# A change to a kernel

A Trainium2 kernel in raw Bass. Each change is traced through the code before it is run; then its result is given, and at the end why.

## The inputs

From the reference program:

~~~python
kernel_name = 'mk_decoder_preln_d2_seqx_r8_85d0f6'
~~~

The reference program's inputs, by name, type and shape:

~~~text
x: float32 [4, 256, 256]
ctx_512: float32 [4, 256, 64]
mask_SxS2_bk1: bool [256, 256]
mask_BxS2_bf0: bool [4, 256]
L0_attn_Wq: float32 [3, 256, 256]
L0_attn_Wk: float32 [3, 256, 256]
L0_attn_Wv: float32 [3, 256, 256]
L0_attn_fc_w: float32 [256, 256]
L0_attn_fc_b: float32 [256]
L0_xattn_W_k: float32 [64, 64]
L0_xattn_b_k: float32 [64]
L0_xattn_ln_gamma: float32 [256]
L0_xattn_ln_beta: float32 [256]
L0_ffn_W_up: float32 [16, 448, 256]
L0_ffn_W_gate: float32 [16, 448, 256]
L0_ffn_W_down: float32 [16, 256, 448]
L0_ffn_gate_inp: float32 [16, 256]
L1_attn_Wq: float32 [256, 256]
L1_attn_Wk: float32 [256, 256]
L1_attn_Wv: float32 [256, 256]
L1_attn_Wb: float32 [256, 16]
L1_attn_bb: float32 [16]
L1_attn_Wo: float32 [256, 256]
L1_xattn_Wq: float32 [64, 64]
L1_xattn_bq: float32 [64]
L1_xattn_Wk: float32 [64, 64]
L1_xattn_bk: float32 [64]
L1_ffn_gate_w: float32 [256, 64]
L1_ffn_gate_proj: float32 [64, 256, 96]
L1_ffn_up_proj: float32 [64, 256, 96]
L1_ffn_down_proj: float32 [64, 96, 256]
~~~

## The kernel

This version passes the check below. Parts that the changes do not touch are left out, as marked.

~~~python
from contextlib import ExitStack
import numpy as np
import concourse.bass as bass
from concourse import mybir
F32 = mybir.dt.float32
F32R = mybir.dt.float32r
BF16 = mybir.dt.bfloat16
F16 = mybir.dt.float16
I32 = mybir.dt.int32
U8 = mybir.dt.uint8
ALU = mybir.AluOpType
ACT = mybir.ActivationFunctionType
AX = mybir.AxisListType
P = 128
B, S, C = 4, 256, 256
TOKENS = B * S
TILES = TOKENS // P
TPB = S // P
KC = C // P
# ... lines 20 to 46 left out
    def link(instruction):
        count[0] += 1
        instruction.then_inc(semaphore, 1)
        engine.wait_ge(semaphore, count[0])
# ... lines 51 to 55 left out
        link(dve.scalar_tensor_tensor(out=t, in0=out, scalar=-0.5, in1=out, op0=ALU.mult, op1=ALU.mult))
        link(dve.tensor_tensor(t, t, v, ALU.mult))
        link(dve.scalar_tensor_tensor(out=out, in0=t, scalar=1.5, in1=out, op0=ALU.add, op1=ALU.mult))
def split_matmul(pe, out, stationary, moving, start, stop):
    for n, (a, b) in enumerate(PASSES):
        last = pe.matmul(out, stationary[a], moving[b], start=start and n == 0, stop=stop and n == 2,
                         skip_group_check=True)
    return last
def prologue(nc, k, io, norm):
    sem = lambda name: stage_semaphore(nc, k, name)
    with ExitStack() as own:
# ... lines 67 to 79 left out
        KVT, KV, QX, KX, M_, G_ = range(6)
# ... lines 81 to 83 left out
        with nc.Block() as block:
# ... lines 85 to 97 left out
            def _(pool):
                pool.memset(k.ident[:], 0.0).then_inc(ident_set, 1)
# ... lines 100 to 103 left out
            def _(pe):
                pe.wait_ge(loaded_ctx, 16 * 7)
                pe.wait_ge(ones_set, 1)
                for n, (kind, i) in enumerate(jobs):
                    bank = k.ps[:, n % 8, :]
# ... lines 109 to 135 left out
            def _(act):
                for n, (kind, i) in enumerate(jobs):
                    bank = k.ps[:, n % 8, :]
                    act.wait_ge(product, n + 1)
                    if kind in (KVT, QX, KX):
                        out = {KVT: k.kv_t, QX: q_x, KX: k_x}[kind]
                        act.activation(out[:, i * 512:(i + 1) * 512], bank[0:DC, :], ACT.Copy).then_inc(high_out, 1)
                    elif kind == KV:
                        act.activation(k.kv[:].rearrange("p t d -> p (t d)"), bank, ACT.Copy).then_inc(high_out, 1)
# ... lines 145 to 152 left out
            def _(dve):
# ... lines 154 to 157 left out
                for n in splits:
                    kind, i = jobs[n]
                    dve.wait_ge(high_out, n + 1)
                    half = k.m_ if kind == M_ else k.g_
                    dve.scalar_tensor_tensor(
# ... lines 163 to 165 left out
                        op0=ALU.mult, op1=ALU.subtract).then_inc(low_out, 1)
                norm.split_low(dve)
def norm_tensors(nc, k, scope, whole=True):
    k.norms += 1
    k.xn = scope.enter_context(nc.sbuf_tensor(f"xn_{k.norms}", [P, TILES, C], F32))
    k.xt = [scope.enter_context(nc.sbuf_tensor(f"xt{s}_{k.norms}", [P, KC, TOKENS], F32R)) for s in range(2)]
    k.xt_whole = scope.enter_context(nc.sbuf_tensor(f"xt_whole_{k.norms}", [P, KC, TOKENS], F32)) if whole else None
class LayerNorm:
    def __init__(self, nc, k, name):
        sem = lambda what: stage_semaphore(nc, k, f"{name}_{what}")
        self.k = k
        self.stats, self.step, self.normed = sem("stats"), sem("step"), sem("normed")
        self.turned, self.high_out, self.low_out = sem("turned"), sem("high"), sem("low")
    def normalise(self, dve, arrivals=None):
        k, stats, normed = self.k, self.stats, self.normed
        st, mv, rstd, t = k.ln_stats, k.ln_mv, k.ln_rstd, k.ln_t
        link = make_link(dve, self.step)
# ... lines 183 to 192 left out
        for i in range(TILES):
            dve.tensor_scalar(k.xn[:, i, :], k.x[:, i, :], mv[:, i, 0:1], rstd[:, i:i + 1],
                              ALU.subtract, ALU.mult).then_inc(normed, 1)
    def split_low(self, dve):
        k, high_out, low_out = self.k, self.high_out, self.low_out
        for i in range(TILES):
            dve.wait_ge(high_out, i + 1)
            dve.tensor_tensor(k.xt[1][:, :, i * P:(i + 1) * P],
                              k.ps[:, i % 4, 0:KC * P].rearrange("p (a c) -> p a c", a=KC),
                              k.xt[0][:, :, i * P:(i + 1) * P].bitcast(F32), ALU.subtract).then_inc(low_out, 1)
# ... lines 203 to 219 left out
class Router:
    def __init__(self, nc, k, name, weights, experts):
        self.k, self.weights, self.experts = k, weights, experts
    def multiply(self, pe, norm):
        k, gate_w = self.k, self.weights.gate_w
        pe.wait_ge(self.weights.gate_in, 16)
        for t in range(TILES):
            pe.wait_ge(norm.high_out, t + 1)
            for c in range(KC):
                last = pe.matmul(k.ps[:, 6, t * self.experts:(t + 1) * self.experts],
                                 k.xt_whole[:, c, t * P:(t + 1) * P], gate_w[:, c, :], start=c == 0, stop=c == KC - 1,
                                 skip_group_check=True)
# ... lines 232 to 264 left out
def attention0(nc, k, io):
    sem = lambda what: stage_semaphore(nc, k, f"a0_{what}")
    with ExitStack() as own:
# ... lines 268 to 279 left out
        scored, maxed, exped, e_high, e_low = sem("scored"), sem("maxed"), sem("exped"), sem("e_high"), sem("e_low")
        valued, v_done, summed, added, step = sem("valued"), sem("v_done"), sem("summed"), sem("added"), sem("step")
        y_jobs = [(h, m, half) for h in range(AH) for m in range(KC) for half in range(2)]
        its = [(b, h) for b in range(B) for h in range(AH)]
        with nc.Block() as block:
            @block.sync
            def _(sp):
                sp.dma_start(fcb[:], io["a0_fcb"].rearrange("(a n) -> a n", a=1).broadcast_to([P, C])).then_inc(bias_in, 16)
# ... lines 288 to 294 left out
            def _(pe):
# ... lines 296 to 304 left out
                def attend(n):
# ... lines 306 to 308 left out
                    if h == 0 and b >= 2:
                        pe.wait_ge(added, b - 1)
# ... lines 311 to 319 left out
                for n, (b, h) in enumerate(its):
# ... lines 321 to 329 left out
                    last.then_inc(scored, 1)
# ... lines 331 to 364 left out
            def _(dve):
# ... lines 366 to 371 left out
                def add(b):
# ... lines 373 to 376 left out
                    dve.tensor_tensor(xb, k.ps[:, b % 2, :].rearrange("p (t c) -> p t c", t=TPB), xb, ALU.add)\
                       .then_inc(added, 1)
                def maxima(n):
                    dve.wait_ge(scored, n + 1)
# ... lines 381 to 406 left out
def cross0(nc, k, io, weights):
    sem = lambda what: stage_semaphore(nc, k, f"x0_{what}")
    with ExitStack() as own:
# ... lines 410 to 419 left out
        sim_product, stats, step, ready, exped, added = (sem("sim_product"), sem("stats"), sem("step"), sem("ready"),
                                                         sem("exped"), sem("added"))
        scaled, scores_product, scores_out = sem("scaled"), sem("scores_product"), sem("scores_out")
        scale = float(C) ** -0.5
        with nc.Block() as block:
            @block.sync
            def _(sp):
                for tile, row in ((gamma, io["x0_gamma"]), (beta, io["x0_beta"])):
                    sp.dma_start(tile[:], row.rearrange("(a n) -> a n", a=1).broadcast_to([P, S])).then_inc(loaded, 16)
                weights.fetch_first(sp)
                sp.wait_ge(scores_out, B)
# ... lines 431 to 470 left out
            def _(dve):
# ... lines 472 to 484 left out
                for t in range(TILES):
                    dve.scalar_tensor_tensor(out=sim[:, t, :], in0=k.ps[:, 4 + t // TPB, (t % TPB) * S:(t % TPB + 1) * S],
                                             scalar=k.ln_mv[:, t, 0:1], in1=gamma[:], op0=ALU.subtract, op1=ALU.mult)\
                        .then_inc(scaled, 1)
                for t in range(TILES):
                    dve.wait_ge(scaled, t + 1)
# ... lines 491 to 493 left out
                for t in range(TILES):
                    dve.wait_ge(exped, t + 1)
                    link(dve.reciprocal(rden[:, t:t + 1], den[:, t:t + 1]))
                    dve.scalar_tensor_tensor(out=k.x[:, t, :], in0=sim[:, t, :], scalar=rden[:, t:t + 1],
                                             in1=k.x[:, t, :], op0=ALU.mult, op1=ALU.add).then_inc(added, 1)
                dve.wait_ge(added, TILES)
def top_weights(dve, link, k, logits, r, chosen, width, top, wait_exp, signal_exp):
    for t in range(TILES):
        last = dve.max(r.top8[:, t, :], logits[:, t, 0:width])
# ... lines 503 to 510 left out
        last = dve.match_replace(chosen[:, t, :], r.top8[:, t, :], logits[:, t, :], -r.least)
# ... lines 512 to 525 left out
SLOTS = P
# ... lines 527 to 529 left out
ROW = C + E0
# ... lines 531 to 536 left out
class Experts0Tables:
    def __init__(self, nc, k, io, own):
        sem = lambda what: stage_semaphore(nc, k, f"e0_{what}")
# ... lines 540 to 542 left out
        self.before = tmp("before", [P, P], BF16)
# ... lines 544 to 556 left out
        self.rows = nc.dram_tensor("e0_rows", (TOKENS + SLOTS, ROW), F32, kind="Internal").ap()
# ... lines 558 to 575 left out
        down, at = self.sources[2][pair], 2 * KC * H0
# ... lines 577 to 604 left out
    def write_rows(self, sp, norm):
        k = self.k
        sp.wait_ge(self.const_set, 14)
        sp.dma_start(self.rows[TOKENS:TOKENS + SLOTS, :], self.zero[:]).then_inc(self.rows_out, 16)
# ... lines 609 to 611 left out
        sp.dma_start(self.rows[0:TOKENS, 0:C].rearrange("(t p) c -> p t c", p=P), k.xn[:]).then_inc(self.rows_out, 16)
        sp.wait_ge(self.rows_out, 16 * 2)
        sp.wait_ge(self.total_out, 16 * 2)
def experts0(nc, k, io, tables):
    sem = lambda what: stage_semaphore(nc, k, f"e0_{what}")
    with ExitStack() as own:
# ... lines 618 to 650 left out
        step, shifted, exped, w_ready = sem("step"), sem("shifted"), sem("exped"), sem("w_ready")
# ... lines 652 to 657 left out
        down_done, scaled = sem("down_done"), sem("scaled")
        scattered = k.ctx.enter_context(nc.semaphore("e0_scattered"))
        with nc.Block() as block:
# ... lines 661 to 683 left out
            def _(pool):
# ... lines 685 to 692 left out
                def scatter(b):
                    pool.wait_ge(scaled, b + 1)
# ... lines 695 to 707 left out
            def _(pe):
# ... lines 709 to 755 left out
                def down(b):
                    pe.wait_ge(ht_out, b + 1)
                    if b >= 1:
                        pe.wait_ge(scaled, b)
# ... lines 760 to 783 left out
            def _(act):
# ... lines 785 to 797 left out
                def scale(b):
# ... lines 799 to 802 left out
                    act.activation(y[:, b % 2, :], k.ps[:, 4, 0:C], ACT.Copy, scale=wcol[:, b:b + 1])\
                       .then_inc(scaled, 1)
# ... lines 805 to 814 left out
            def _(dve):
# ... lines 816 to 836 left out
                dve.tensor_tensor(wt[:], wt[:], wsum[:].rearrange("p (t a) -> p t a", a=1).broadcast_to([P, TILES, E0]),
                                  ALU.mult).then_inc(w_ready, 1)
# ... lines 839 to 863 left out
                def places(b):
                    some = slice(b, b + CHUNK0)
# ... lines 866 to 908 left out
HN, HD = 16, 16
BLOCK = 32
SLOT = 64
# ... lines 912 to 915 left out
BLOCKS1 = S // BLOCK
LQ, LK, RK = range(3)
KK, QK = range(2)
def attention1(nc, k, io):
    sem = lambda what: stage_semaphore(nc, k, f"a1_{what}")
    with ExitStack() as own:
# ... lines 922 to 926 left out
        et_qk = [tmp(f"et1{j}", [P, HN, E1COLS], F32) for j in range(2)]
        third = lambda j, n: et_qk[j][:].rearrange("p h c -> p (h c)")[:, n * TILES * HN * HD:(n + 1) * TILES * HN * HD]
        v = third(1, 0).rearrange("p (t g i d) -> p t g i d", t=TILES, g=4, i=HN // 4)
        turned = [[half.rearrange("p (x i s) -> p x i s", x=2, i=2) for half in (region[:, 0:2 * 2 * S], region[:, 2 * 2 * S:])]
# ... lines 931 to 937 stand in the diff
                for a, part in enumerate((0, 1, 0) if m == RK else (0, 0, 1)):
                    for i in range(2):
                        first = SLOT * i + HD * a
# ... lines 941 to 957 stand in the diff
            sem("o_product"), sem("o_ready"), sem("den_ready"), sem("den_turned"), sem("den_out"), sem("wo_product"),
            sem("added"))
        diag_out, scaled, u_zeroed = sem("diag_out"), sem("scaled"), sem("u_zeroed")
        identb = tmp("identb", [P, P], BF16)
# ... lines 962 to 965 left out
        inv = inv_pad[:, 0:BLOCK, :]
        eye = tmp("eye", [P, BLOCK // 2, BLOCK // 2], F32)
        with ExitStack() as first:
# ... lines 969 to 977 left out
            def fetch(sp, norm):
# ... lines 979 to 984 left out
                sp.dma_start(bb[:], io["a1_bb"].rearrange("(a n) -> a n", a=1).broadcast_to([P, HN])).then_inc(w_in, 16)
# ... lines 986 to 989 left out
            def prepare(pool, norm):
# ... lines 991 to 994 left out
                pool.memset(inv, 0.0).then_inc(const_set, 1)
# ... lines 996 to 1097 left out
        dg = tmp("dg", [P, 4, HN // 4, TPB, BLOCK], F32)
        blk_pad = tmp("blk", [P, BLOCK + 1, BLOCK], F32)
        blk = blk_pad[:, 0:BLOCK, :]
        prod = tmp("prod", [P, BLOCK * BLOCK], F32)
# ... lines 1102 to 1105 left out
        s_of_block = lambda b: s_rows[:, b % 2, 0:BLOCK]
# ... lines 1107 to 1111 left out
        xt = [tmp(f"xtri{j}", [P, HN // 4, BLOCKS1, BLOCK], F32) for j in range(2)]
        PAIRS1 = HN
# ... lines 1114 to 1118 left out
        rest_solved = lambda b, s, part: 2 * (7 * b + s - 1) + (part + 1) * done_by(b)
        quarter = lambda h: slice(BLOCK * (h % 4), BLOCK * (h % 4 + 1))
        pair_of = lambda b, n: (PAIRS1 * b + n, n // (HN // 2), 2 * (n % (HN // 2)))
        HB = BLOCK // 2
# ... lines 1123 to 1135 stand in the diff
            b, rest = divmod(step - at, PAIRS1)
            return b if rest == 0 and 0 <= b < B else -1
        def events(step, table):
            return [(due(step, at), table[at]) for at in table if due(step, at) >= 0]
        diagonal_of = lambda t: (t[:].rearrange("p r c -> p (r c)").rearrange("p (g m) -> p g m", g=2)
                                 [:, :, 0:HB * BLOCK].rearrange("p g (r c) -> p g r c", r=HB))
        inv_d, l_d = diagonal_of(inv_pad), diagonal_of(blk_pad)
        def invert_diagonal(engine, link, terms, j):
            if j == 0:
                return engine.tensor_tensor(inv_d[:, :, :, 0:HB], eye[:].rearrange("p (o c) r -> p o c r", o=1).broadcast_to([P, 2, HB, HB]),
                                            l_d[:, :, :, 0:HB].rearrange("p g r c -> p g c r"), ALU.subtract)
            n = HB - 1 - j
            terms = terms[:, 0:2 * j * n].rearrange("p (g c i) -> p g c i", g=2, c=j)
            below = inv_d[:, :, 0:j, j + 1:HB]
# ... lines 1150 to 1155 stand in the diff
                pool.memset(u[:], 0.0).then_inc(u_zeroed, 1)
                link = make_link(pool, d_step)
                def diagonal(b, n):
# ... lines 1159 to 1209 stand in the diff
                                 turned[B - 1][part].rearrange("p x i s -> p (x i s)")).then_inc(qk_out, 16)
                for q in range(P // BLOCK):
# ... lines 1212 to 1235 stand in the diff
                    at, kind, head = pair_of(b, n)
                    if at >= 2:
                        pe.wait_ge(exped, at - 1)
                    if n == 0:
# ... lines 1240 to 1243 left out
                    for i in range(2):
                        g, rows = (head + i) // 2, slice(SLOT * i, SLOT * i + 3 * HD)
                        bank = k.ps[:, 2 * (at % 2) + i, :]
                        pe.matmul(bank[:, 0:P], left[rows, g, 0:P], right[rows, g, 0:P], start=True, stop=False,
                                  skip_group_check=True)
                        pe.matmul(bank[:, P:E1COLS], left[rows, g, P:S], right[rows, g, 0:S], start=False, stop=False,
                                  skip_group_check=True)
                    for i in range(2):
                        bank = k.ps[:, 2 * (at % 2) + i, :]
                        pe.matmul(bank[:, 0:E1COLS], identb[:], nothing[:].broadcast_to([P, E1COLS]), start=False, stop=False,
                                  skip_group_check=True)
                        for col in (0, 2 * P):
                            last = pe.matmul(bank[:, col:col + P], identb[:], mask[kind][:], start=False, stop=True,
                                             skip_group_check=True)
                    last.then_inc(scored, 1)
# ... lines 1259 to 1269 left out
                def turn_s(b):
                    pe.wait_ge(s_ready, b + 1)
                    if b >= 2:
                        pe.wait_ge(added, b - 1)
                    if b >= 1:
                        pe.wait_ge(s_in, b)
                    s = s_by_quarter[:, b % 2, :, :, :]
                    for q in range(P // BLOCK):
                        rows = slice(BLOCK * q, BLOCK * (q + 1))
                        pe.matmul(k.ps[rows, 7, 0:BLOCK], s.rearrange("p g i t -> p (g i t)"), k.ident[:, rows], start=True,
                                  stop=True, skip_group_check=True)
                    for q in range(P // BLOCK):
                        for g in range(4):
                            n = HN // 4 * TPB
                            last = pe.matmul(k.ps[BLOCK * g:BLOCK * (g + 1), 7, BLOCK + n * q:BLOCK + n * (q + 1)],
# ... lines 1285 to 1290 stand in the diff
                        return
                    pe.wait_ge(u_out, solved(b, s, part))
                    a, sums = et[KK][b % 2], k.ps[:, bank_of(part), 0:HN // 4 * HD].rearrange("p (i d) -> p i d", d=HD)
                    if t == 1:
                        for h in heads_of(b, part):
                            last = pe.matmul(sums[quarter(h), h // 4, :], a[:, h, P + BLOCK * q:P + BLOCK * (q + 1)], u_of(0, h),
                                             start=h // 4 == heads_of(b, part)[0] // 4, stop=q == 0,
                                             skip_group_check=True)
                    if q > 0:
                        col = (2 * P if t else 0) + BLOCK * q
                        for h in heads_of(b, part):
                            last = pe.matmul(sums[quarter(h), h // 4, :], a[0:BLOCK * q, h, col:col + BLOCK],
                                             u_of(t, h)[0:BLOCK * q, :], start=t == 0, stop=True, skip_group_check=True)
                    last.then_inc(r_product, done_by(b))
                def solve_block(b, s, part):
                    q = s % 4
                    rows = slice(BLOCK * q, BLOCK * (q + 1))
# ... lines 1308 to 1314 stand in the diff
                            pe.wait_ge(o_product, b)
                            pe.wait_ge(den_out, b)
                    if s > 0:
                        pe.wait_ge(r_ready, rest_solved(b, s, part))
                    for h in heads_of(b, part):
                        right = rhs[quarter(h), h // 4, :] if s else vq[quarter(h), 0, TPB * b, h // 4, :]
                        last = pe.matmul(k.ps[quarter(h), bank_of(part), 256 + h // 4 * HD:256 + (h // 4 + 1) * HD],
                                         xt[b % 2][quarter(h), h // 4, s, :], right, start=True, stop=True,
                                         skip_group_check=True)
                    last.then_inc(u_product, done_by(b))
                def attend(b, heads):
                    if heads[0] == 0:
# ... lines 1327 to 1333 stand in the diff
                        at = S * (h // 8)
                        pe.matmul(k.ps[rows, 7, at:at + S], u_padded(0, h), a[:, h, 0:S], start=h < 8 and h % 2 == 0,
                                  stop=False, skip_group_check=True)
                        last = pe.matmul(k.ps[rows, 7, at + P:at + S], u_padded(1, h), a[:, h, S:S + P], start=False,
                                         stop=True, skip_group_check=True)
# ... lines 1339 to 1355 left out
                for step in range(LAST):
                    rows = events(step, SOLVE)
# ... lines 1358 to 1364 left out
                    if 1 <= step <= PAIRS:
                        turn_e((step - 1) // PAIRS1, (step - 1) % PAIRS1)
                    for b, row in rows:
                        for part in parts(b):
                            solve_block(b, row, part)
                    for b, heads in events(step, ATTEND):
                        attend(b, heads)
                    if due(step, TURN_DEN) >= 0:
# ... lines 1373 to 1378 stand in the diff
                    at, kind, head = pair_of(b, n)
                    act.wait_ge(maxed, 2 * (at + 1))
                    if at >= 2:
                        act.wait_ge(e_turned, 2 * (at - 1))
                        if (at - 2) % PAIRS1 < HN // 2:
                            last_b, last_n = (at - 2) // PAIRS1, (at - 2) % PAIRS1
                            act.wait_ge(diag_out, 8 * (HN // 2 * last_b + last_n + 1))
                    for i in range(2):
                        bank = k.ps[:, 2 * (at % 2) + i, :]
# ... lines 1388 to 1411 left out
                for step in range(LAST):
                    done = due(step, OUT_DEN)
                    if done >= 0:
                        act.wait_ge(den_turned, done + 1)
                        act.activation(ot[:].rearrange("p c s -> p (c s)"), k.ps[:, 6, :], ACT.Copy).then_inc(den_out, 1)
# ... lines 1417 to 1421 left out
            def _(dve):
                link = make_link(dve, done_step)
                dve.wait_ge(u_zeroed, 1)
                def maxima(b, n):
                    at, kind, head = pair_of(b, n)
                    dve.wait_ge(scored, at + 1)
# ... lines 1428 to 1431 left out
                def factors(b):
                    dve.wait_ge(exped, PAIRS1 * b + HN // 2)
                    link(dve.reciprocal(rden[:], den[:, KK, b % 2, :, :]))
                    s = srow[:, b, :, :]
                    link(dve.tensor_tensor(s, rden[:], beta[:, TPB * b:TPB * (b + 1), :].rearrange("p t h -> p h t"),
                                           ALU.mult))
                    link(dve.tensor_tensor(s, s, not_first[:].rearrange("p (a t) -> p a t", a=1).broadcast_to([P, HN, TPB]),
                                           ALU.mult))
                    if b >= 2:
                        dve.wait_ge(s_turn, b - 1)
                    dve.tensor_copy(s_by_quarter[:, b % 2, :, :, :], s.rearrange("p (i g) t -> p g i t", g=4))\
                       .then_inc(s_ready, 1)
# ... lines 1444 to 1460 stand in the diff
                            right = blk[:, HB:BLOCK, a:HB].rearrange("p (o j) k -> p o j k", o=1)\
                                .broadcast_to([P, n, HB, HB - a])
                            to, negate = wt[:, a:z, :], False
                        else:
                            terms = prod[:, 0:HB * n * z].rearrange("p (c i j) -> p c i j", c=HB, i=n)
                            left = wt[:, :, 0:z].rearrange("p c (o j) -> p c o j", o=1).broadcast_to([P, HB, n, z])
                            right = inv[:, HB:HB + z, HB + a:HB + z].rearrange("p (o j) i -> p o i j", o=1)\
                                .broadcast_to([P, HB, n, z])
                            to, negate = inv[:, 0:HB, HB + a:HB + z], True
                        link(dve.tensor_tensor(terms, left, right, ALU.mult))
                        last = dve.tensor_reduce(to, terms, AX.X, ALU.add, negate=negate)
                        if (kind, z) == ("Y", HB):
                            last.then_inc(inverted, 1)
                        else:
                            link(last)
# ... lines 1476 to 1484 stand in the diff
                    if s == 1 and part == 0:
                        if b == 0:
                            dve.wait_ge(v_in, 16 * 16)
                        dve.wait_ge(s_in, b + 1)
                    dve.wait_ge(r_product, rest_solved(b, s, part))
                    some = slice(heads_of(b, part)[0] // 4, (heads_of(b, part)[-1] + 1) // 4)
# ... lines 1491 to 1496 left out
                def out_u(b, s, part):
                    t, q = s // 4, s % 4
                    rows = slice(BLOCK * q, BLOCK * (q + 1))
                    dve.wait_ge(u_product, solved(b, s + 1, part))
# ... lines 1501 to 1507 left out
                    last.then_inc(u_out, done_by(b))
# ... lines 1509 to 1517 left out
                def weigh_o(b):
                    dve.wait_ge(den_out, b + 1)
                    dve.wait_ge(o_product, b + 1)
                    flat = ot[:].rearrange("p c s -> p (c s)")
                    dve.tensor_tensor(flat, k.ps[:, 7, :], flat, ALU.mult).then_inc(o_ready, 1)
                def add(b):
                    dve.wait_ge(wo_product, b + 1)
                    xb = k.x[:, TPB * b:TPB * (b + 1), :]
                    dve.tensor_tensor(xb, k.ps[:, 7, :].rearrange("p (t c) -> p t c", t=TPB), xb, ALU.add).then_inc(added, 1)
                for step in range(LAST):
                    for b, row in events(step - 1, SOLVE):
                        for part in parts(b):
                            out_u(b, row, part)
                    if step < PAIRS:
                        maxima(step // PAIRS1, step % PAIRS1)
                    for b, row in events(step, SOLVE):
                        for part in parts(b):
                            right_side(b, row, part)
                    for b, columns in events(step, HALVES):
                        if b == B - 1:
                            invert_halves(b, columns)
                    for b, steps in events(step, REST):
                        invert(b, steps)
                    if due(step, INVERT_DEN) >= 0:
                        invert_den(due(step, INVERT_DEN))
                    if due(step, WEIGH_O) >= 0:
                        weigh_o(due(step, WEIGH_O))
                    if due(step, ADD) >= 0:
                        add(due(step, ADD))
                    if due(step, FACTORS) >= 0:
# ... lines 1548 to 1553 stand in the diff
        tmp = lambda name, shape, dt: own.enter_context(nc.sbuf_tensor(f"x1_{name}", shape, dt))
        scores = tmp("scores", [P, TILES, S], F32)
        query_mask = tmp("query_mask", [P, TPB, S], U8)
        key_mask = tmp("key_mask", [P, B, S], U8)
        query_far = tmp("query_far", [P, TPB, S], BF16)
        key_far = tmp("key_far", [P, B, S], BF16)
# ... lines 1560 to 1562 left out
        loaded, step, ready, exped, mask_set = sem("loaded"), sem("step"), sem("ready"), sem("exped"), sem("mask_set")
# ... lines 1564 to 1571 left out
        def convert(act):
            act.activation(identb[:], k.ident[:], ACT.Copy).then_inc(mask_cast, 1)
# ... lines 1574 to 1615 left out
class Experts1Weights:
    def __init__(self, nc, k, io, own):
        sem = lambda what: stage_semaphore(nc, k, f"e1_{what}")
# ... lines 1619 to 1642 left out
    def prepare(self, pool, norm):
        pool.tensor_tensor(self.pattern[:], self.k.ident[:, 0:E1], self.k.ident[:, E1:P], ALU.add).then_inc(self.pattern_set, 1)
# ... lines 1645 to 1658 left out
def experts1(nc, k, io, out, weights):
    sem = lambda what: stage_semaphore(nc, k, f"e1_{what}")
    with ExitStack() as own:
# ... lines 1662 to 1675 left out
        step, shifted, exped = sem("step"), sem("shifted"), sem("exped")
        w_ready, w_turn, w_out = sem("w_ready"), sem("w_turn"), sem("w_out")
        g_product, w_product, u_product = sem("g_product"), sem("w_product"), sem("u_product")
# ... lines 1679 to 1682 left out
        with nc.Block() as block:
# ... lines 1684 to 1701 left out
            def _(pe):
# ... lines 1703 to 1719 left out
                with pe.Fori(0, CHUNKS // RING) as i:
                    for j in range(RING):
                        n = RING * i + j
                        pe.wait_ge(cast_done, n + RING + 1)
                        for half in range(2):
                            tok = slice(half * HALF, (half + 1) * HALF)
                            ring = lambda kind: k.ps[:, (3 * (2 * j + half) + kind) % 4, :]
                            pe.wait_ge(h_done, 2 * n + half + 1)
# ... lines 1728 to 1731 left out
                            pe.wait_ge(silu_done, 2 * n + half + 1)
                            pe.matmul(ring(1), spread[:, bass.ds(n * P, P)], w_turned[:, tok], start=True, stop=True)\
                              .then_inc(w_product, 1)
                            pe.wait_ge(sw_done, 2 * n + half + 1)
# ... lines 1736 to 1738 left out
                            last.then_inc(u_product, 1)
# ... lines 1740 to 1744 left out
            def _(act):
# ... lines 1746 to 1751 left out
                with act.Fori(0, CHUNKS // RING) as i:
                    for j in range(RING):
                        for half in range(2):
# ... lines 1755 to 1757 left out
                            act.activation(sg[:, half, :], k.ps[:, (3 * n) % 4, :], ACT.Silu).then_inc(silu_done, 1)
# ... lines 1759 to 1762 left out
            def _(dve):
# ... lines 1764 to 1774 left out
                with dve.Fori(0, CHUNKS // RING) as i:
                    for j in range(RING):
                        for half in range(2):
# ... lines 1778 to 1784 left out
                            dve.wait_ge(u_product, 2 * RING * i + n + 1)
# ... lines 1786 to 1792 left out
def build_program(nc, io, out):
    with ExitStack() as ctx:
        k = State(ctx)
        sb = lambda name, shape, dt: ctx.enter_context(nc.sbuf_tensor(name, shape, dt))
        k.ps = ctx.enter_context(nc.psum_tensor("ps", [P, 8, 512], F32))
        k.x = sb("x", [P, TILES, C], F32)
        k.ident = sb("ident", [P, P], F32)
# ... lines 1800 to 1807 left out
        k.x_back = [ctx.enter_context(nc.semaphore(f"x_back{b}")) for b in range(B)]
# ... lines 1809 to 1836 left out
def expert_pairs(w, down=False):
    pairs = w.reshape(PAIRS, 2, H0, C)
    rows = np.concatenate([pairs[:, 0, 0:384], pairs[:, 1, 0:384], pairs[:, 0, 384:], pairs[:, 1, 384:]], axis=1)
# ... lines 1840 to 1845 left out
def rope_tables():
    half = HD // 2
# ... lines 1848 to 1875 left out
def kernel(**inputs):
# ... lines 1877 to 1880 left out
    io = {
        name: nc.dram_tensor(f"in_{name}", a.shape, mybir.dt.from_np(a.dtype), kind="ExternalInput").ap()
# ... lines 1883 to 1887 left out
~~~

## The check

Each version is built for the chip and then run in the instruction-level simulator with its race detector on. The run must end, and the outputs must be finite and agree with the reference within bounds. A version can fail by a data race, a semaphore race, a deadlock, NaN or inf, wrong values, a read of memory that it has not written, or a refusal by the build. The simulator fills memory that was never written with NaN and refuses most reads of bytes that still belong to an earlier tile.

## Change 1, to the kernel above

~~~diff
--- before.py
+++ after.py
@@ -931,7 +931,6 @@
                   for region in (third(0, 0), third(0, 1), third(1, 1), third(0, 2))]
         beta = tmp("beta", [P, TILES, HN], F32)
         wo = tmp("wo", [P, KC, C], F32)
-        de = nc.dram_tensor("a1_de", (B, P // BLOCK, 4, HN // 4, TPB, BLOCK, BLOCK), F32, kind="Internal").ap()
         dqk = nc.dram_tensor("a1_dqk", (2, HD, HN // 2, 2, 2, S), F32, kind="Internal").ap()
         def spread_slots(sp, b):
             for m in (LK, RK, LQ):
@@ -941,17 +940,15 @@
                         rows = turned[b][part][:, min(m, 1), i, :] if b < B - 1 else dqk[part, :, :, min(m, 1), i, :]
                         sp.dma_start(lt[b % 2][first:first + HD, m, :, :].bitcast(F32), rows)\
                           .then_inc(queries_in[b % 2] if m == LQ else keys_in[b % 2], 16)
-        dy = nc.dram_tensor("a1_dy", (B, 4, HN // 4, TPB, P // BLOCK, BLOCK, BLOCK), F32, kind="Internal").ap()
         w_in, w_split, const_set = sem("w_in"), sem("w_split"), sem("const_set")
         projected, roped, v_out, rotated = sem("projected"), sem("roped"), sem("v_out"), sem("rotated")
         qk_turned, high_out, low_out = sem("qk_turned"), sem("high_out"), sem("low_out")
         qk_out, keys_in, queries_in = sem("qk_out"), [sem("keys_in0"), sem("keys_in1")], [sem("queries_in0"), sem("queries_in1")]
         done_step, scored, maxed, exped = sem("step"), sem("scored"), sem("maxed"), sem("exped")
-        d_step, d_done, halves_scaled = sem("d_step"), sem("d_done"), sem("halves_scaled")
+        d_step, d_done = sem("d_step"), sem("d_done")
         e_turned, et_out, s_ready, s_turn, s_in = (sem("e_turned"), sem("et_out"), sem("s_ready"), sem("s_turn"),
                                                    sem("s_in"))
-        de_out, blk_in, inverted, dy_out = sem("de_out"), sem("blk_in"), sem("inverted"), sem("dy_out")
-        xt_in = [sem("xt_in0"), sem("xt_in1")]
+        blk_turned, inverted, inv_turned, xt_set = sem("blk_turned"), sem("inverted"), sem("inv_turned"), sem("xt_set")
         v_in = sem("v_in")
         r_product, r_ready, u_product, u_out = sem("r_product"), sem("r_ready"), sem("u_product"), sem("u_out")
         o_product, o_ready, den_ready, den_turned, den_out, wo_product, added = (
@@ -1123,13 +1120,14 @@
         W_AT = 3 * HB * HB
         STEPS = [("W", 0, 3), ("W", 3, 6), ("W", 6, 9), ("W", 9, 13), ("W", 13, 16)]
         STEPS += [("Y", 0, 6), ("Y", 6, 10), ("Y", 10, 13), ("Y", 13, 16)]
-        FACTORS, TURN_S, S_IN = 9, 9, 10
-        HALVES = {12: range(0, 4), 13: range(4, 8), 14: range(8, 12), 15: range(12, 15)}
-        REST = {17: STEPS[0:1], 18: STEPS[1:2] + STEPS[4:5], 19: STEPS[2:4], 20: STEPS[5:6], 21: STEPS[6:7], 22: STEPS[7:8],
-                23: STEPS[8:9]}
-        SOLVE = {26 + s: s for s in range(BLOCKS1)}
-        ATTEND = {34 + n: range(4 * n, 4 * n + 4) for n in range(4)}
-        INVERT_DEN, TURN_DEN, OUT_DEN, WEIGH_O, PROJECT, ADD = 34, 35, 36, 38, 39, 39
+        FACTORS, TURN_S, S_IN, TURN_BLOCKS, SCALE_BLOCKS = 9, 9, 10, (9, 10), (10, 11)
+        HALVES = {11: range(0, 4), 12: range(4, 8), 13: range(8, 12), 14: range(12, 15)}
+        REST = {16: STEPS[0:1], 17: STEPS[1:2] + STEPS[4:5], 18: STEPS[2:4], 19: STEPS[5:6], 20: STEPS[6:7], 21: STEPS[7:8],
+                22: STEPS[8:9]}
+        TURN_INVERSE, OUT_INVERSE = (19, 23), (20, 23)
+        SOLVE = {24 + s: s for s in range(BLOCKS1)}
+        ATTEND = {32 + n: range(4 * n, 4 * n + 4) for n in range(4)}
+        INVERT_DEN, TURN_DEN, OUT_DEN, WEIGH_O, PROJECT, ADD = 32, 33, 34, 36, 37, 37
         PAIRS = PAIRS1 * B
         LAST = PAIRS1 * (B - 1) + ADD + 1
         def due(step, at):
@@ -1150,6 +1148,11 @@
             link(engine.tensor_tensor(terms, inv_d[:, :, 0:j, j:j + 1].broadcast_to([P, 2, j, n]),
                                       l_d[:, :, j + 1:HB, j:j + 1].rearrange("p g i o -> p g o i").broadcast_to([P, 2, j, n]), ALU.mult))
             return engine.tensor_tensor(below, below, terms, ALU.subtract)
+        LEFT = (range(0, 6), range(6, HB))
+        of_bank = lambda bank, at, rows, n: k.ps[:, bank, at:at + rows * n].rearrange("p (n r) -> p n r", r=n)
+        lower_turned = of_bank(7, 2 * BLOCK, HB, HB)
+        left_turned = of_bank(7, 2 * BLOCK + HB * HB, len(LEFT[0]), BLOCK), of_bank(7, 0, len(LEFT[1]), BLOCK)
+        inverse_turned = of_bank(6, 0, HB, BLOCK), of_bank(7, 0, HB, BLOCK)
         with nc.Block() as block:
             @block.gpsimd
             def _(pool):
@@ -1159,51 +1162,30 @@
                     at, kind, head = pair_of(b, n)
                     pool.wait_ge(exped, at + 1)
                     if n == 0 and b >= 1:
-                        pool.wait_ge(de_out, 16 * 4 * b)
+                        pool.wait_ge(blk_turned, 2 * b)
                     for q in range(P // BLOCK):
                         for t in range(TPB):
                             col = (2 * P if t else 0) + BLOCK * q
                             rows = slice(BLOCK * q, BLOCK * (q + 1))
                             pool.tensor_copy(dg[rows, head % 4:head % 4 + 2, head // 4, t, :], e[rows, at % 2, :, col:col + BLOCK])\
                                 .then_inc(diag_out, 1)
-                def scale_rest(b):
-                    pool.tensor_tensor(blk[:, HB:BLOCK, 0:HB], blk[:, HB:BLOCK, 0:HB],
-                                       s_of_block(b)[:, HB:BLOCK].rearrange("p (r o) -> p r o", o=1).broadcast_to([P, HB, HB]),
-                                       ALU.mult).then_inc(scaled, 1)
                 for b in range(B):
                     for n in range(HN // 2):
                         diagonal(b, n)
-                    pool.wait_ge(blk_in, 16 * (b + 1))
-                    pool.wait_ge(s_in, b + 1)
-                    of_halves = s_of_block(b).rearrange("p (g r o) -> p g r o", g=2, o=1).broadcast_to([P, 2, HB, HB])
-                    pool.tensor_tensor(l_d[:, :, :, 0:HB], l_d[:, :, :, 0:HB], of_halves, ALU.mult).then_inc(halves_scaled, 1)
                     if b == B - 1:
-                        scale_rest(b)
                         continue
-                    pool.wait_ge(halves_scaled, b + 1)
+                    pool.wait_ge(scaled, 2 * (b + 1))
                     if b >= 1:
-                        pool.wait_ge(dy_out, 16 * b)
+                        pool.wait_ge(inv_turned, 2 * b)
                     for j in range(HB - 1):
                         last = invert_diagonal(pool, link, d_prod, j)
                         if j < HB - 2:
                             link(last)
                         else:
                             last.then_inc(d_done, 1)
-                    scale_rest(b)
                     pool.wait_ge(d_done, b + 1)
-                    pool.wait_ge(scaled, b + 1)
             @block.sync
             def _(sp):
-                def blocks_out(b):
-                    sp.wait_ge(diag_out, 8 * (HN // 2) * (b + 1))
-                    for q in range(P // BLOCK):
-                        sp.dma_start(de[b, q].rearrange("g i t r c -> r (g i t) c"),
-                                     dg[BLOCK * q:BLOCK * (q + 1), :, :, :, :].rearrange("r g i t c -> r (g i t) c"))\
-                          .then_inc(de_out, 16)
-                def blocks_in(b):
-                    sp.wait_ge(de_out, 16 * 4 * (b + 1))
-                    sp.dma_start(blk.rearrange("p r c -> p (r c)"),
-                                 de[b].rearrange("q g i t r c -> (q g i t) (r c)")).then_inc(blk_in, 16)
                 spread_slots(sp, 1)
                 for part in range(2):
                     sp.dma_start(dqk[part].rearrange("d g x i s -> (d g) (x i s)"),
@@ -1212,24 +1194,9 @@
                     for g in range(4):
                         sp.dma_start(vq[BLOCK * g:BLOCK * (g + 1), q, :, :, :], v[BLOCK * q:BLOCK * (q + 1), :, g, :, :]).then_inc(v_in, 16)
                 sp.wait_ge(qk_out, 16 * 2)
-                blocks_out(0)
-                blocks_in(0)
-                for b in range(B):
-                    if b + 2 < B:
-                        sp.wait_ge(scored, PAIRS1 * (b + 1))
-                        spread_slots(sp, b + 2)
-                    sp.wait_ge(inverted, b + 1)
-                    sp.dma_start(dy[b].rearrange("g i t q c r -> q (g i t) (c r)"),
-                                 inv.rearrange("p c r -> p (c r)")).then_inc(dy_out, 16)
-                    sp.wait_ge(dy_out, 16 * (b + 1))
-                    if b >= 2:
-                        sp.wait_ge(u_product, 16 * (b - 1))
-                    for g in range(4):
-                        sp.dma_start(xt[b % 2][BLOCK * g:BLOCK * (g + 1), :, :, :].rearrange("c i s r -> c (i s) r"),
-                                     dy[b, g].rearrange("i t q c r -> c (i t q) r")).then_inc(xt_in[b % 2], 16)
-                    if b + 1 < B:
-                        blocks_out(b + 1)
-                        blocks_in(b + 1)
+                for b in range(B - 2):
+                    sp.wait_ge(scored, PAIRS1 * (b + 1))
+                    spread_slots(sp, b + 2)
             @block.tensor
             def _(pe):
                 def scores(b, n):
@@ -1285,6 +1252,38 @@
                                              k.ident[:, BLOCK * q:BLOCK * (q + 1)], s[:, g, :, :].rearrange("p i t -> p (i t)"),
                                              start=True, stop=True, skip_group_check=True)
                     last.then_inc(s_turn, 1)
+                def turn_blocks(b, part):
+                    if part == 0:
+                        pe.wait_ge(diag_out, 8 * (HN // 2) * (b + 1))
+                    else:
+                        pe.wait_ge(scaled, 2 * b + 1)
+                    columns = dg[:].rearrange("p g i t c -> p c (g i t)")
+                    for q in range(P // BLOCK):
+                        rows = slice(BLOCK * q, BLOCK * (q + 1))
+                        for c in range(HB, BLOCK) if part == 0 else ():
+                            pe.matmul(lower_turned[rows, c - HB, :], columns[:, c, :], k.ident[:, BLOCK * q + HB:BLOCK * (q + 1)],
+                                      start=True, stop=True, skip_group_check=True)
+                        for n, c in enumerate(LEFT[part]):
+                            last = pe.matmul(left_turned[part][rows, n, :], columns[:, c, :], k.ident[:, rows], start=True,
+                                             stop=True, skip_group_check=True)
+                    last.then_inc(blk_turned, 1)
+                def turn_inverse(b, half):
+                    if half == 0:
+                        pe.wait_ge(d_done, b + 1)
+                        if b >= 1:
+                            pe.wait_ge(den_out, b)
+                            pe.wait_ge(u_out, 16 * b)
+                    else:
+                        pe.wait_ge(inverted, b + 1)
+                        if b >= 1:
+                            pe.wait_ge(added, b)
+                    rows_of = inv.rearrange("p c r -> p r c")
+                    blocks = k.ident[:].rearrange("p (q g i t) -> p g i t q", q=P // BLOCK, g=4, i=HN // 4)
+                    for g in range(4):
+                        for r in range(HB):
+                            last = pe.matmul(inverse_turned[half][BLOCK * g:BLOCK * (g + 1), r, :], rows_of[:, HB * half + r, :],
+                                             blocks[:, g, :, :, :], start=True, stop=True, skip_group_check=True)
+                    last.then_inc(inv_turned, 1)
                 def solve_rest(b, s, part):
                     t, q = s // 4, s % 4
                     if s == 0:
@@ -1308,7 +1307,7 @@
                     if s == 0 and part == 0:
                         if b == 0:
                             pe.wait_ge(v_in, 16 * 16)
-                        pe.wait_ge(xt_in[b % 2], 16 * 4 * (b // 2 + 1))
+                        pe.wait_ge(xt_set, 2 * (b + 1))
                         pe.wait_ge(et_out, 2 * PAIRS1 * b + (HN if b < B - 1 else 2 * HN))
                         if b >= 1:
                             pe.wait_ge(u_out, 16 * b)
@@ -1327,7 +1326,7 @@
                         pe.wait_ge(u_out, 16 * (b + 1))
                         pe.wait_ge(et_out, 2 * PAIRS1 * (b + 1))
                         if b + 1 < B:
-                            pe.wait_ge(s_in, b + 2)
+                            pe.wait_ge(scaled, 2 * (b + 2))
                     a = et[QK][b % 2]
                     for h in heads:
                         rows = slice(2 * HD * (h % 8 // 2), 2 * HD * (h % 8 // 2 + 1))
@@ -1373,6 +1372,12 @@
                         turn_den(due(step, TURN_DEN))
                     if due(step, TURN_S) >= 0:
                         turn_s(due(step, TURN_S))
+                    for half in range(2):
+                        if due(step, TURN_BLOCKS[half]) >= 0:
+                            turn_blocks(due(step, TURN_BLOCKS[half]), half)
+                    for half in range(2):
+                        if due(step, TURN_INVERSE[half]) >= 0:
+                            turn_inverse(due(step, TURN_INVERSE[half]), half)
             @block.scalar
             def _(act):
                 def exps(b, n):
@@ -1444,17 +1449,30 @@
                 def bring_s(b):
                     dve.wait_ge(s_turn, b + 1)
                     if b >= 2:
-                        dve.wait_ge(scaled, b - 1)
                         dve.wait_ge(r_ready, 14 * (b - 1))
                     dve.tensor_copy(s_rows[:, b % 2, :], k.ps[:, 7, 0:2 * BLOCK]).then_inc(s_in, 1)
+                def scale_blocks(b, part):
+                    dve.wait_ge(blk_turned, 2 * b + part + 1)
+                    if part == 0:
+                        dve.wait_ge(s_in, b + 1)
+                        dve.tensor_tensor(blk[:, HB:BLOCK, HB:BLOCK].rearrange("p r c -> p c r"), lower_turned,
+                                          s_of_block(b)[:, HB:BLOCK].rearrange("p (c r) -> p c r", c=1)
+                                          .broadcast_to([P, HB, HB]), ALU.mult)
+                    some = LEFT[part]
+                    dve.tensor_tensor(blk[:, :, some[0]:some[-1] + 1].rearrange("p r c -> p c r"), left_turned[part],
+                                      s_of_block(b).rearrange("p (c r) -> p c r", c=1).broadcast_to([P, len(some), BLOCK]),
+                                      ALU.mult).then_inc(scaled, 1)
+                def out_inverse(b, half):
+                    dve.wait_ge(inv_turned, 2 * b + half + 1)
+                    dve.tensor_copy(xt[b % 2][:].rearrange("p i s (h r) -> p h r (i s)", h=2)[:, half, :, :], inverse_turned[half])\
+                       .then_inc(xt_set, 1)
                 wt = prod[:, W_AT:W_AT + HB * HB].rearrange("p (c j) -> p c j", c=HB)
                 def invert(b, steps):
                     for kind, a, z in steps:
                         n = z - a
                         if (kind, a) == ("W", 0):
-                            dve.wait_ge(scaled, b + 1)
-                            if b < B - 1:
-                                dve.wait_ge(d_done, b + 1)
+                            dve.wait_ge(scaled, 2 * (b + 1))
+                            dve.wait_ge(d_done, b + 1)
                         if kind == "W":
                             terms = prod[:, 0:n * HB * (HB - a)].rearrange("p (c j k) -> p c j k", c=n, j=HB)
                             left = inv[:, a:z, a:HB].rearrange("p c (o k) -> p c o k", o=1).broadcast_to([P, n, HB, HB - a])
@@ -1476,9 +1494,13 @@
                 def invert_halves(b, columns):
                     for j in columns:
                         if j == 0:
-                            dve.wait_ge(halves_scaled, b + 1)
-                            dve.wait_ge(dy_out, 16 * b)
-                        link(invert_diagonal(dve, link, prod, j))
+                            dve.wait_ge(scaled, 2 * (b + 1))
+                            dve.wait_ge(inv_turned, 2 * b)
+                        last = invert_diagonal(dve, link, prod, j)
+                        if j < HB - 2:
+                            link(last)
+                        else:
+                            last.then_inc(d_done, 1)
                 def right_side(b, s, part):
                     if s == 0:
                         return
@@ -1548,6 +1570,12 @@
                         factors(due(step, FACTORS))
                     if due(step, S_IN) >= 0:
                         bring_s(due(step, S_IN))
+                    for part in range(2):
+                        if due(step, SCALE_BLOCKS[part]) >= 0:
+                            scale_blocks(due(step, SCALE_BLOCKS[part]), part)
+                    for half in range(2):
+                        if due(step, OUT_INVERSE[half]) >= 0:
+                            out_inverse(due(step, OUT_INVERSE[half]), half)
 def cross1(nc, k, io, weights):
     sem = lambda what: stage_semaphore(nc, k, f"x1_{what}")
     with ExitStack() as own:
~~~

### Trace

1. The diff, in order.
- DRAM `de` and `dy` go, with `halves_scaled`, `de_out`, `blk_in`, `dy_out` and `xt_in`. `blk_turned`, `inv_turned` and `xt_set` arrive.
- The schedule moves: SOLVE 24, ATTEND 32, ADD 37, with new TURN_BLOCKS (9,10), SCALE_BLOCKS (10,11), TURN_INVERSE (19,23), OUT_INVERSE (20,23).
- Views of banks 6 and 7 are added.
- Pool loses its scaling and waits on `scaled` and `inv_turned`.
- SP loses both round trips and keeps `spread_slots`.
- PE gains `turn_blocks` and `turn_inverse`. The waits before solve and attend change.
- DVE gains `scale_blocks` and `out_inverse`. `bring_s` loses its `scaled` wait, and `invert_halves` increments `d_done`.

2. Extents in bank 7. `lower_turned` is columns 64 to 320 (16*16). `left_turned[0]` is 320 to 512 (6*32). `left_turned[1]` is 0 to 320 (10*32). Both inverse views are 16*32 = 512. Each fits one bank.

3. Values of `turn_blocks`. The stationary operand is `columns[:, c, :]`, 128 by 32 (g,i,t), and the moving operand is a slice of `k.ident`. So out[git, r] = dg[32q+r, git, c], at partitions (q g i t), as the old DMA placed it. All 128 partitions of `dg` are written by the four q copies. The scale is `s_of_block` along r, the same row factor as before. All 16 left columns (6+10) cover all 32 rows.

4. Is the unwritten corner `blk[:, 0:16, 16:32]` read? `l_d` splits 1056 elements into 528 each, and 528 is row 16, column 16; only columns 0:HB are used. The W step reads `blk[:, HB:BLOCK, a:HB]`. Neither touches the corner.

5. Does PE write bank 7 in `turn_blocks(b,0)` while DVE's `bring_s` reads columns 0:64? The Trainium skill says two engines on one bank and quadrant collide even at different columns. The PE wait is only `diag_out`, and `bring_s` waits for `s_turn`. But `bring_s` sits in DVE step 16b+10, behind `maxima` of that step, which waits `scored, at + 1`. PE runs `turn_blocks` in step 16b+9. If scores of pair 16b+10 are issued in step 16b+10, they follow it, and matmuls complete in order by the skill. The last case is step 58, below PAIRS = 64, so the gate exists for every batch. The call site of `scores` is left out. The printed `turn_e` at step-1 and `maxima` at step fit one pair per step.

6. `turn_blocks(b,1)` overwrites columns 0:320. It waits `scaled` 2b+1, raised by the second instruction of part 0, after `bring_s` and the lower product on the in-order DVE. Part 1 is then read at DVE step 11 after `blk_turned` 2b+2. Next PE users of bank 7: `attend(b-1)` at relative 16 waits `scaled` 2(b+1), the same count. For b=0 it is `turn_inverse(0,1)`, behind `inverted` 1, itself after `scaled` 2.

7. `turn_s(b)` against `out_inverse(b-1,1)`, relative step 7: solve row 0 of b-1 at relative 8 waits `xt_set` 2b before PE reaches `turn_s` at 9. Ordered.

8. Bank 6. `turn_inverse(b,0)` at relative 19 waits `den_out` b and `u_out` 16b, so ACT's read and the previous solve are over. The next solve waits `xt_set` 2(b+1). Half 1 in bank 7 waits `added` b. The attend groups, relative 16 to 19, stay open only while bank 7 gets no other matmul; half 1 comes at 23, after the add at 21. No start flag cuts into them.

9. Is half 0 final when turned? It reads inv[c, r] with r<16: the top diagonal block, finished at `d_done`, and c>=16, which keeps `pool.memset(inv, 0.0)`. Y writes `inv[:, 0:HB, HB+a:HB+z]`, r>=16, disjoint bytes. Half 1 waits `inverted`. For reuse, pool waits `inv_turned` 2b, and DVE at b=3 waits 6.

10. Output mapping of `turn_inverse`: moving ident columns in order (i,t,q) give out[c, (i t q)] = inv[(q g i t), c, r] at partitions 32g+c. The destination `xt` merges (i s) with s=4t+q. Same layout. The moving operand is [128,4,2,4] against a flat 32-wide output: 128 partitions plus three free dimensions, 32 elements each side. Whether the builder demands equal shapes is not printed; the Trainium skill describes patterns of this rank as encodable (4-D).

11. `d_done`: pool raises 1, 2, 3; DVE raises 4 at j=14 (HALVES 14). DVE waited for 3 in `invert(2)` before, so pool's wait for 3 cannot be met by the fourth. `invert(3)` waits 4, which also closes the dropped `link`.

12. `xt[b%2]` reuse: PE finished solving b-2 before `turn_inverse(b)` in its own order, and `out_inverse` waits `inv_turned`. `s_rows` reuse: its readers are now DVE itself, and `invert(b-2)` waited `scaled` 2(b-1), with `r_ready` still awaited. `blk` reuse: pool's last reads precede `d_done` b, waited by DVE in `invert(b-1)`; its own reads ended at step 18.

13. `dg` reuse: `diagonal(b,0)` waits `blk_turned` 2b, both parts of b-1.

14. Deadlock test, b=0. PE step 9 needs `diag_out` 64, from pairs 0 to 7, all scored by step 7. PE step 10 needs `scaled` 1 from DVE step 10, which needs scores 10 and blk_turned 1, both earlier on PE. Pool needs `scaled` 2 (DVE step 11). PE step 19 needs `d_done` 1 from pool. PE step 23 needs `inverted` 1 (DVE 22). DVE 23 sets `xt_set` 2 and PE 24 uses it. Middle, b=2: pool needs `inv_turned` 4, from PE relative step 7. Last, b=3: `added` 3 comes at relative 21, `scaled` 8 at 11. No cycle.

15. SP: the old loop called `spread_slots` for b=0 and 1 only, which `range(B - 2)` keeps, with the same `scored` waits.

16. Weighing. The riskiest access is the PE write of bank 7 in `turn_blocks(b,0)` beside `bring_s`; `dve.wait_ge(scored, at + 1)` in `maxima` orders it, given the usual placement of `scores`. The second risk is the moving operand's shape. Nothing printed fails, so a pass is the forecast.

Verdict before the run: it passes the check (chance of passing: 77 in 100).

### Result

The version deadlocked.

~~~text
DeadlockException: Deadlock detected!
simulate(): machine quiescent with 40 timeline(s) still parked — deadlock:
  Core 0: DVE waits for an instruction of its own.
  The program has branches, so an instruction said to be still to come may never run.
  Core 0: DVE is stuck at I-14443 (EventSemaphore, just before kernel.py:1143): a1_scaled (Sem239) is 7 a
~~~

## Trying a fix

The message has DVE parked on `a1_scaled` at 7, behind an increment of its own; the wanted count is cut off. `HALVES` starts at relative step 11, and `invert_halves` runs only for b = 3, so in step 59 it waits `scaled, 2 * (b + 1)`, which is 8. `SCALE_BLOCKS` puts part 1, the eighth increment, in the same step 59, but the DVE loop calls `scale_blocks` after `invert_halves`. Part 0 in step 58 left 7. The changed line `HALVES = {11: ...}` set this off. The repair must put that wait after both scalings in DVE's program order. Moving the scaling loop up would put part 0 ahead of `bring_s` in step 10, whose `s_in` it awaits. Starting the halves at 12 leaves the call order alone and still ends before REST at 16.

~~~diff
--- before.py
+++ after.py
@@ -1122,5 +1122,5 @@
         STEPS += [("Y", 0, 6), ("Y", 6, 10), ("Y", 10, 13), ("Y", 13, 16)]
         FACTORS, TURN_S, S_IN, TURN_BLOCKS, SCALE_BLOCKS = 9, 9, 10, (9, 10), (10, 11)
-        HALVES = {11: range(0, 4), 12: range(4, 8), 13: range(8, 12), 14: range(12, 15)}
+        HALVES = {12: range(0, 4), 13: range(4, 8), 14: range(8, 12), 15: range(12, 15)}
         REST = {16: STEPS[0:1], 17: STEPS[1:2] + STEPS[4:5], 18: STEPS[2:4], 19: STEPS[5:6], 20: STEPS[6:7], 21: STEPS[7:8],
                 22: STEPS[8:9]}
~~~

At b = 3 the wait for 8 now stands in step 60, after `scale_blocks(3, 1)` in step 59. Column 14 raises `d_done` to 4 in relative step 15, before REST waits for it at 16 and `turn_inverse` at 19. `inv_turned` 6 comes from relative step 7. No new count arises. The remaining risk is a fault that the deadlock hid in the last batch, such as bank 7 sharing, so a pass is likely but not certain. Chance of passing: 85 in 100.

The patched version passed the check.

The pass confirms that the wait for the eighth increment was the deadlock and that no second fault shows under the check; the patched version was not run on a chip. The patch cures the fault, for the wait now follows its increment in the DVE's own order. It gives up one part of the change, the start of the last batch's halves one step earlier. The REST, solve and inverse schedule keeps its new steps. Calling `bring_s` and then `scale_blocks` ahead of `invert_halves` is another place to mend.

## Why change 1 failed

The rule comes from the code and the message: a wait blocks the later instructions of its own queue, so an engine cannot wait for an increment that its own later code makes. Batches 0 to 2 escape because Pool waits for `scaled` there, on another engine. Before the change Pool raised `halves_scaled` for every batch. The Trainium skill's page on debugging hangs lists an unsatisfiable semaphore wait as a cause of kernel hangs, so a chip should hang too (not run).

The trace in hindsight. Step 14 went wrong. For the last batch it set down only the arrival steps of `added` 3 and of `scaled` ("`scaled` 8 at 11") and concluded "No cycle". It did not check whether an increment and a wait in the same step number come in the needed order. The printed DVE loop showed that `invert_halves(b, columns)` stands before `add(due(step, ADD))` and `factors(due(step, FACTORS))`, and that the new `scale_blocks` call follows them.

The same step traced waits between engines for batch 0, where Pool does the inversion. It did not trace the branch for `b == B - 1`, where waiter and producer are both DVE. Step 11 had even looked at the inversion of b = 3, but only for `d_done`. Step 16 then ranked a bank 7 access and an operand shape as the risks and left out this wait, so its "Nothing printed fails" was false as well. Neither of those two showed a fault when the patched version ran. The count of 8 itself was right, as were the extents in step 2.

To carry over. When work moves onto the engine that also waits for it, and both are dispatched from a step table, compare their call order inside the shared step body for every batch, above all a last batch that takes its own branch.
